# A change to a kernel

A Trainium2 kernel in raw Bass. Each change is traced through the code before it is run; then its result is given, and at the end why.

## The inputs

The reference program's inputs, by name, type and shape:

~~~text
L0_attn_x: float32 [8, 1024, 128]
L0_attn_Qw: float32 [128, 128]
L0_attn_Kw: float32 [128, 128]
L0_attn_Vw: float32 [128, 128]
L0_ffn_Wg: float32 [16, 128]
L0_ffn_bias_corr: float32 [16]
L0_ffn_W1: float32 [16, 64, 128]
L0_ffn_W2: float32 [16, 128, 64]
L0_ffn_Ws1: float32 [128, 128]
L0_ffn_Ws2: float32 [128, 128]
~~~

## The kernel

This version passes the check below. Parts that the changes do not touch are left out, as marked.

~~~python
# ... lines 1 to 5 stand in the diff
F32 = mybir.dt.float32
F32R = mybir.dt.float32r
BF16 = mybir.dt.bfloat16
F16 = mybir.dt.float16
I32 = mybir.dt.int32
ALU = mybir.AluOpType
ACT = mybir.ActivationFunctionType
AX = mybir.AxisListType
P = 128
# ... lines 15 to 19 left out
ROUTE_EPS = 1e-20
ABSENT = -3.0e38
PICKED = 3.4028234663852886e38
# ... lines 23 to 29 stand in the diff
        self.var_done = sem(tag + "var_done")
        self.rstd_done = sem(tag + "rstd_done")
        self.shift_done = sem(tag + "shift_done")
# ... lines 33 to 41 left out
        self.sig_done = sem(tag + "sig_done")
# ... lines 43 to 60 left out
        self.res_done = sem(tag + "res_done")
class AttentionSems:
    def __init__(self, sem):
# ... lines 64 to 68 left out
        self.zhi_done = sem("a_zhi_done")
        self.zlo_done = sem("a_zlo_done")
        self.q_done = sem("a_q_done")
# ... lines 72 to 78 stand in the diff
        self.plo_done = sem("a_plo_done")
        self.pT_in = [sem(f"a_pT_in{r}") for r in range(4)]
        self.z16hi_done = sem("a_z16hi_done")
        self.z16lo_done = sem("a_z16lo_done")
        self.mix_done = sem("a_mix_done")
        self.uT_done = sem("a_uT_done")
# ... lines 85 to 87 left out
def macaron_kernel(nc, x, Qw, Kw, Vw, Wg, bias_corr, W1, W2, Ws1, Ws2, out):
    B, S, D = x.shape
    E, I, _ = W1.shape
    NT = B * S // P
    TG = 4
    GT = TG * P
    NG = NT // TG
    F = E * I + Ws1.shape[0]
    NCH = F // P
    NC = E * I // P
    QT = S // P
    EG = E // N_GRP
    UN = 2
    AHEAD = 4
# ... lines 102 to 105 left out
    PR = 4
# ... lines 107 to 111 left out
    with ExitStack() as ctx:
        def sb(name, shape, dt=F32):
            return ctx.enter_context(nc.sbuf_tensor(name, shape, dt))
        def sem(name):
            return ctx.enter_context(nc.semaphore(name))
# ... lines 117 to 127 left out
        EP = P // TG
# ... lines 129 to 132 left out
        m_f = sb("m_f", [P, P])
# ... lines 134 to 148 left out
        a_mv = sb("a_mv", [P, QT, 2])
# ... lines 150 to 171 left out
        wb = sb("wb", [P, UN, NC, GT])
        s_sb = sb("s_sb", [P, RING, GT])
        shared = sb("shared", [P, PR * S])
        shared_r = sb("shared_r", [P, 2 * RING * GT], F32R)
        g_f = shared[:, 0:RING * GT].rearrange("p (r n) -> p r n", r=RING)
        g_hi = shared_r[:, 0:RING * GT].rearrange("p (r n) -> p r n", r=RING)
# ... lines 178 to 190 stand in the diff
        prob = s_sb[:, 0:AHEAD, :].rearrange("p r n -> p (r n)").rearrange("p (r n) -> p r n", r=PF)
        HQ = QT // 2
        prob16 = shared[:].bitcast(F16).rearrange("p (r k s n) -> p r k s n", r=PR, k=QT, s=2)
        pT16 = [w_raw[:, 0:HQ * HQ * P].bitcast(F16).rearrange("p (k s q) -> p k s q", k=HQ, s=2),
                wb[:, 1].rearrange("p c n -> p (c n)")[:, 0:QT * HQ * P].bitcast(F16).rearrange("p (k s q) -> p k s q", k=QT, s=2)]
        uT = s_sb[:, AHEAD:AHEAD + 2, :]
        psum = ctx.enter_context(nc.psum_tensor("psum", [P, 8, 512], F32))
        up_ps = [psum[:, b, :] for b in range(HB)]
        o_ps = [psum[:, 3, :], psum[:, 4, :]]
        tr_ps = psum[:, 5, :]
        lg_ps = psum[:, 6, 0:P]
        strips_ps = psum[:, 6, 2 * P:3 * P]
# ... lines 203 to 209 stand in the diff
                ends = itertools.accumulate((TG * E,) * 5 + (TG * N_GRP,) * 2 + (E, 2 * TG, TG))
                cut = [home[:, a:b] for a, b in itertools.pairwise((0, *ends))]
                per_tile = lambda ap: ap.rearrange("p (t e) -> p t e", t=TG)
                self.inv, self.root, self.choice, self.masked = (per_tile(ap) for ap in cut[0:4])
                self.beats = cut[4].rearrange("p (t g j) -> p t g j", t=TG, g=N_GRP)
                self.top_sum = cut[5]
                self.gscore = per_tile(cut[6])
                self.bias = cut[7]
# ... lines 218 to 225 stand in the diff
        x_rest = sem("x_rest")
        wg_in, bias_in, w1_in, w2_in, small_in = sem("wg_in"), sem("bias_in"), sem("w1_in"), sem("w2_in"), sem("small_in")
        const_done, self_done = sem("const_done"), sem("const_self")
        wgT_done, wgT_copied = sem("wgT_done"), sem("wgT_copied")
        wt_done, wt_hi, wt_lo = sem("wt_done"), sem("wt_hi"), sem("wt_lo")
        m_done, m_copied, m_hi_done, m_ready = sem("m_done"), sem("m_copied"), sem("m_hi_done"), sem("m_ready")
        stored = sem("stored")
        FF = [FfnSems(sem, "f0_"), FfnSems(sem, "f1_")]
        AT = AttentionSems(sem)
        def wait(eng, s, value):
            if not (isinstance(value, int) and value <= 0):
                eng.wait_ge(s, value)
# ... lines 238 to 241 left out
        def _(sp):
# ... lines 243 to 255 left out
            def prob_transpose(b, t):
                half, q0 = t // HQ, (t % HQ) * P
                sp.wait_ge(AT.plo_done, QT * b + t + 1)
                wait(sp, AT.mix_done, 4 * (b - 1) + t // 2 + 1)
                sp.dma_start_transpose(pT16[half].rearrange("p k s q -> p (k s) q")[:, 0:2 * (t + 1), q0:q0 + P],
                                       prob16[:, t % PR].rearrange("p k s n -> p (k s n)")[:, 0:2 * P * (t + 1)]).then_inc(AT.pT_in[t % PR], 16)
            def ffn(phase):
# ... lines 263 to 267 left out
                def spread(n, u):
                    sp.wait_ge(F.w_stored, 16 * (n + 1))
                    if phase == 1 and isinstance(n, int) and n < UN:
                        if n == 0:
                            sp.wait_ge(FF[0].s_done, NG * NCH)
                        else:
                            sp.wait_ge(AT.mix_done, 4 * B)
                    if not (isinstance(n, int) and n < 2):
                        sp.wait_ge(F.s_done, NCH * (n - 2) + NC)
                    for half in range(2):
                        cs = slice(half * NC // 2, (half + 1) * NC // 2)
                        for e in range(P // I):
                            src = scratch[phase, bass.ds(n, 1)].rearrange("n (c e) t -> (n e) c t", e=P // I)[e:e + 1, cs, :]
                            sp.dma_start(wb[e * I:(e + 1) * I, u, cs], src.broadcast_to([I, NC // 2, GT])).then_inc(F.w_loaded[u][half], 16)
                def store(g):
                    sp.wait_ge(F.res_done, g + 1)
# ... lines 284 to 309 left out
        def _(pool):
# ... lines 311 to 320 left out
            def inv_std(S_, n, var, out_, readers):
# ... lines 322 to 324 left out
                nc.gpsimd.tensor_tensor(out_, var, neg_half[:, 0:out_.shape[1]], ALU.pow).then_inc(S_.rstd_done, 1)
            def attention_inv(b):
                inv_std(AT, b, a_mv[:, :, 1], a_rstd[:], [(AT.zn_done, 2 * b)])
            def ffn(F):
# ... lines 329 to 332 left out
                def lo_part(m, j):
# ... lines 334 to 336 left out
                    nc.gpsimd.tensor_tensor(g_lo[:, j % RING, :], g_f[:, j % RING, :], g_hi[:, j % RING, :].bitcast(F32),
                                            ALU.subtract).then_inc(F.glo_done, 1)
                def x_lo_part(g, u):
                    pool.wait_ge(F.xhi_done, g + 1)
                    nc.gpsimd.tensor_tensor(x_lo[:, u, :], x_f[:, u, :], x_hi[:, u, :].bitcast(F32),
                                            ALU.subtract).then_inc(F.xlo_done, 1)
# ... lines 343 to 380 left out
                def body(i, last):
                    for u in range(UN):
                        g = i * UN + u
                        for c in range(NCH):
# ... lines 385 to 389 left out
                            if last and F is FF[0] and j == 4:
                                attention_inv(0)
                            if not (last and j + AHEAD >= UN * NCH):
                                lo_part(i * (UN * NCH) + j + AHEAD, (j + AHEAD) % (UN * NCH))
                def run():
                    body(0, False)
                    with pool.Fori(1, NG // UN - 1) as i:
                        body(i, False)
                    body(NG // UN - 1, True)
# ... lines 399 to 420 stand in the diff
            start0()
            run0()
            attention(start_behind1)
# ... lines 424 to 426 left out
        def _(sc):
            copy = lambda o, i, scale=1.0: nc.scalar.activation(o, i, ACT.Copy, scale=scale)
# ... lines 429 to 433 left out
            def normalise(F, g, t):
                if t == 0:
                    sc.wait_ge(F.shift_done, g + 1)
                    wait(sc, F.xnT_done, g)
                ins = nc.scalar.activation(xn[:, t, :], x_sb[:, bass.ds(g * TG + t, 1), :].rearrange("p t d -> p (t d)"),
                                           ACT.Identity, bias=shift[:, t:t + 1], scale=rstd[:, t:t + 1])
                if t == TG // 2 - 1:
                    ins.then_inc(F.xn_done, 1)
                if t == TG - 1:
                    ins.then_inc(F.xn2_done, 1)
            def ffn(F, phase):
                def x_copy(g, u, src):
# ... lines 446 to 448 left out
                    copy(x_f[:, u, :], src).then_inc(F.xf_done, 1)
                def x_hi_copy(g, u):
# ... lines 451 to 454 left out
                    copy(x_hi[:, u, :], x_f[:, u, :]).then_inc(F.xhi_done, 1)
                def lgT_copy(g):
                    sc.wait_ge(F.lgT_done, g - PREP + 2)
                    wait(sc, F.lg_done, g)
                    copy(lgT[:], strips_ps).then_inc(F.lgT_copied, 1)
                def sigmoid_of_strips(g, u, src):
                    sc.wait_ge(F.lg_done, g + 1)
                    wait(sc, F.wsum_done, g - 1)
                    nc.scalar.activation(scores[:, u], src.rearrange("p (t e) -> p t e", t=TG)[:, :, 0:E],
                                         ACT.Sigmoid).then_inc(F.sig_done, 1)
                def sigmoid(g, u, src, by_exp=False):
                    sc.wait_ge(F.lg_done, g + 1)
                    wait(sc, F.wsum_done, g - 1)
                    nc.scalar.activation(scores[:, u].rearrange("p t e -> p (t e)"), src[:, 0:TG * E],
                                         ACT.Exp if by_exp else ACT.Sigmoid, scale=-1.0 if by_exp else 1.0).then_inc(F.sig_done, 1)
                def wT_copy(g, src):
                    sc.wait_ge(F.scwT_done, g + 1)
                    wait(sc, F.w_stored, 16 * g)
                    copy(wT[:], src[0:E * TG, 0:P]).then_inc(F.wT_done, 1)
                def oT_copy(g, u):
                    sc.wait_ge(F.down_done, NCH * (g + 1))
                    wait(sc, F.oTr_done, g)
                    copy(oT[:], o_ps[u]).then_inc(F.oT_copied, 1)
# ... lines 478 to 486 left out
                def opening():
                    first_half(0)
                    sc.wait_ge(wgT_done, 1)
                    copy(wgT[:, 0:E], lg_ps[:, 0:E]).then_inc(wgT_copied, 1)
# ... lines 491 to 550 left out
                def run(first_extra, last_extra):
# ... lines 552 to 554 left out
                    body(NG // UN - 1, False, True, last_extra)
                def close():
                    oT_copy(NG - 1, (NG - 1) % UN)
                return opening, start, lead, run, close
            def attention(close_ffn, start_ffn, lead_ffn):
                A = AT
                def z_hi_copy(b, u, half, src):
                    sc.wait_ge(A.t_done, 2 * b + half + 1)
                    copy(z_hi[:, u, half * 512:half * 512 + 512], src).then_inc(A.zhi_done, 1)
                def q_hi_copy(b, u, half, src):
                    sc.wait_ge(A.q_done, 2 * b + half + 1)
                    copy(q_hi[u][:, half * 512:half * 512 + 512], src).then_inc(A.qhi_done, 1)
# ... lines 567 to 589 stand in the diff
                    if k == 11:
                        z_hi_copy(0, 0, 1, u_ps[0])
                    if k == 13:
                        q_hi_copy(0, 0, 0, misc_ps)
                def run():
                    for b in range(B):
                        u = b % UN
                        for t in range(QT):
                            if t == 0 and b == 0:
# ... lines 599 to 619 stand in the diff
                    start_ffn(16)
                    for r in range(2):
                        sc.wait_ge(A.pT_in[r], 16 * 2 * B)
# ... lines 623 to 628 left out
            def weights_hi(w):
# ... lines 630 to 632 left out
                if w < 2:
                    copy(flat(w1_hi, w), src).then_inc(wt_hi, 1)
                elif w < 4:
                    for n, c in enumerate(WHOLE):
                        if c // 4 == w - 2:
                            copy(w2_f[:, n, :], src[:, (c % 4) * P:(c % 4 + 1) * P])
                    copy(flat(w2_hi, w - 2), src).then_inc(wt_hi, 1)
                else:
                    copy(w1_hi[:, NC, :], src[:, 0:P])
                    copy(w2_hi[:, NC, :], src[:, P:2 * P])
                    copy(qkT[:].rearrange("p c n -> p (c n)"), src[:, 2 * P:4 * P]).then_inc(wt_hi, 1)
# ... lines 644 to 650 stand in the diff
            opening0, _, _, run0, close0 = ffn(FF[0], 0)
            _, start1, lead1, run1, close1 = ffn(FF[1], 1)
            opening0()
# ... lines 654 to 659 left out
        def _(v):
# ... lines 661 to 663 left out
            nc.vector.memset(cand[:, :, E:E + 4], ABSENT).then_inc(FF[0].stat, 1)
            nc.vector.memset(scw[:, E:, :], 0.0).then_inc(FF[0].stat, 1)
            n_const = 2
            v.wait_ge(FF[0].stat, n_const)
            def weights_lo(w):
# ... lines 669 to 671 left out
                if w < 2:
                    tt(flat(w1_lo, w), src, f32(flat(w1_hi, w)), ALU.subtract).then_inc(wt_lo, 1)
                elif w < 4:
                    tt(flat(w2_lo, w - 2), src, f32(flat(w2_hi, w - 2)), ALU.subtract).then_inc(wt_lo, 1)
                else:
                    tt(w1_lo[:, NC, :], src[:, 0:P], f32(w1_hi[:, NC, :]), ALU.subtract)
                    tt(w2_lo[:, NC, :], src[:, P:2 * P], f32(w2_hi[:, NC, :]), ALU.subtract).then_inc(wt_lo, 1)
# ... lines 679 to 688 left out
            def norm_eps(S_, n, mv_, tiles, base, out_, scale=1.0):
                v.wait_ge(S_.stat, base + (n + 1) * (2 * tiles))
                nc.vector.tensor_scalar(out_, mv_[:, 0:tiles, 1], LN_EPS, scale, ALU.add, ALU.mult).then_inc(S_.var_done, 1)
            def ffn(F, phase):
# ... lines 693 to 697 left out
                def bias_copy(tiles):
                    nc.vector.tensor_copy(tiles.bias, bias_bc[:]).then_inc(F.bias_done, 1)
                def norm_shift(g):
# ... lines 701 to 703 left out
                    nc.vector.scalar_tensor_tensor(shift[:], home(g, PREP).mv[:, :, 0], -1.0, rstd[:, 0:TG],
                                                   ALU.mult, ALU.mult).then_inc(F.shift_done, 1)
                def stats(g, tiles):
                    norm_stats(F, bn, g * TG, tiles)
                def mean(g):
                    wait(v, F.shift_done, g)
                    norm_mean(F, g, bn, home(g, PREP).mv, TG, base)
                    norm_eps(F, g, home(g, PREP).mv, TG, base, var)
                def normalise(g, t):
                    v.wait_ge(F.shift_done, g + 1)
                    wait(v, F.xnT_done, g)
                    ins = nc.vector.tensor_scalar(xn[:, t, :], x_sb[:, bass.ds(g * TG + t, 1), :].rearrange("p t d -> p (t d)"),
                                                  rstd[:, t:t + 1], shift[:, t:t + 1], ALU.mult, ALU.add)
                    if t == TG - 1:
                        ins.then_inc(F.xn2_done, 1)
                def route(g, u, part):
# ... lines 720 to 723 left out
                    def do(ins):
                        ins.then_inc(F.route, 1)
# ... lines 726 to 838 left out
                def gate(i, c, m, j, u):
# ... lines 840 to 844 left out
                    if c < NC:
                        ins = nc.vector.scalar_tensor_tensor(s_, h_, 0.0, wb[:, u, c, :], ALU.max, ALU.mult)
                    else:
                        ins = nc.vector.tensor_scalar(s_, h_, 0.0, None, ALU.max)
# ... lines 849 to 887 left out
                def start(k):
# ... lines 889 to 902 left out
                    if phase == 0 and k == 17:
                        v.wait_ge(m_hi_done, 1)
                        tt(m_lo[:], m_f[:], f32(m_hi[:]), ALU.subtract).then_inc(m_ready, 1)
# ... lines 906 to 933 left out
                def run(first_extra, last_extra):
# ... lines 935 to 939 left out
                    body(NG // UN - 1, False, True, last_extra)
                def close():
                    residual(NG - 1)
                return opening, start, lead, run, close
            def attention(close_ffn, start_ffn, lead_ffn):
                A = AT
                def z_lo_part(b, u, half, src):
                    v.wait_ge(A.zhi_done, 2 * b + half + 1)
                    cs = slice(half * 512, half * 512 + 512)
                    tt(z_lo[:, u, cs], src, f32(z_hi[:, u, cs]), ALU.subtract).then_inc(A.zlo_done, 1)
                def q_lo_part(b, u, half, src):
                    v.wait_ge(A.qhi_done, 2 * b + half + 1)
                    cs = slice(half * 512, half * 512 + 512)
# ... lines 953 to 969 stand in the diff
                    for t in range(half * HQ, (half + 1) * HQ):
                        ins = nc.vector.tensor_scalar(zn[:, t, :], x_sb[:, bass.ds(b * QT + t, 1), :].rearrange("p t d -> p (t d)"),
                                                      a_mv[:, t, 0:1], a_rstd[:, t:t + 1], ALU.subtract, ALU.mult)
                    ins.then_inc(A.zn_done, 1)
                def finish(b, u, half):
                    v.wait_ge(A.exp_done, QT * b + (half + 1) * HQ)
                    nc.vector.reciprocal(rinv[:, half, :], rsum[:, u, half * HQ:(half + 1) * HQ]).then_inc(A.rinv_done, 1)
                    v.wait_ge(A.out_done, 2 * b + half + 1)
                    v.wait_ge(A.rinv_done, 2 * b + half + 1)
                    for t in range(HQ):
                        xs = x_sb[:, bass.ds(b * QT + half * HQ + t, 1), :].rearrange("p t d -> p (t d)")
                        ins = nc.vector.scalar_tensor_tensor(xs, misc_ps[:, t * P:(t + 1) * P], rinv[:, half, t:t + 1], xs,
                                                             ALU.mult, ALU.add)
                    ins.then_inc(A.fin_done, 1)
                def begin(k):
                    if k == 0:
                        v.wait_ge(FF[0].res_done, S // GT)
                        stats(0, 0)
                    if k == 1:
                        stats(0, 1)
                    if k == 2:
                        mean(0)
# ... lines 992 to 1000 stand in the diff
                        z_lo_part(0, 0, 1, u_ps[0])
                    if k == 14:
                        q_lo_part(0, 0, 0, misc_ps)
                def run():
                    for b in range(B):
                        u = b % UN
                        for t in range(QT):
                            row_max(b, t, u)
# ... lines 1009 to 1038 stand in the diff
                        lead_ffn(c)
                def end(k):
                    if k == 0:
                        finish(B - 1, (B - 1) % UN, 1)
                return begin, run, end
            opening0, _, _, run0, close0 = ffn(FF[0], 0)
            _, start1, lead1, run1, close1 = ffn(FF[1], 1)
# ... lines 1046 to 1052 left out
        def _(pe):
            mm = nc.tensor.matmul
# ... lines 1055 to 1058 left out
            def weights_transpose(w):
# ... lines 1060 to 1071 left out
                for c, src in enumerate(srcs):
                    ins = nc.tensor.transpose(dst[:, c * P:(c + 1) * P], src, ident[:])
                ins.then_inc(wt_done, 1)
            def attention_matrix():
                mm(o_ps[1][:, 0:P], qkT[:, 0, :], qkT[:, 1, :], start=True, stop=True).then_inc(m_done, 1)
            def ffn(F, phase):
                def xn_transpose(g, dst):
                    pe.wait_ge(F.xn_done, g + 1)
                    pe.wait_ge(F.xn2_done, g + 1)
                    for t in range(TG):
                        ins = nc.tensor.transpose(dst[:, t * P:(t + 1) * P], xn[:, t, :], ident[:])
                    ins.then_inc(F.xnT_done, 1)
                def logits(g, u, dst, wT_copied=0):
                    pe.wait_ge(F.xf_done, g + 1)
                    wait(pe, F.sig_done, g)
                    wait(pe, F.wT_done, wT_copied)
                    for t in range(TG):
                        ins = mm(dst[:, t * E:(t + 1) * E], x_f[:, u, t * P:(t + 1) * P], wgT[:, 0:E], start=True, stop=True)
                    ins.then_inc(F.lg_done, 1)
                def logit_strips(g, u, wT_copied):
                    pe.wait_ge(F.xf_done, g + 1)
                    wait(pe, F.sig_done, g)
                    wait(pe, F.wT_done, wT_copied)
                    for t in range(TG):
                        ins = mm(strips_ps[t * EP:(t + 1) * EP, :], wgT[:], x_f[:, u, t * P:(t + 1) * P], start=True, stop=True)
                    ins.then_inc(F.lgT_done, 1)
# ... lines 1098 to 1100 left out
                def w_transpose(g, dst, sigmoids=0):
                    pe.wait_ge(F.scw_done, g + 1)
                    wait(pe, F.sig_done, sigmoids)
# ... lines 1104 to 1121 left out
                def o_transpose(g, copied):
# ... lines 1123 to 1125 left out
                    for t in range(TG):
                        ins = nc.tensor.transpose(tr_ps[:, t * P:(t + 1) * P], oT[:, t * P:(t + 1) * P], ident[:])
                    ins.then_inc(F.oTr_done, 1)
                def opening():
# ... lines 1130 to 1155 left out
                    pe.wait_ge(m_copied, 2)
                    lead(AHEAD - 1)
                def start(k):
                    for n in range(PREP):
                        if k == (2, 4, 10, 17)[n]:
                            wait(pe, F.sig_done, (0, 1, 2, 3)[n])
# ... lines 1162 to 1165 left out
                    if k == 12:
                        pe.wait_ge(F.sig_done, 3)
# ... lines 1168 to 1172 left out
                def body(i, first, last, extra):
                    for u in range(UN):
                        g = i * UN + u
                        for c in range(NCH):
# ... lines 1177 to 1190 left out
                            if c == 7 and not last:
                                wait(pe, F.xf_done, g + PREP)
                                wait(pe, F.res_done, g)
# ... lines 1194 to 1204 left out
            def attention(close_ffn, start_ffn, lead_ffn):
                A = AT
                N1 = FF[1]
                def z_transpose(b, u, half, dst):
                    pe.wait_ge(A.zn_done, 2 * b + half + 1)
                    for t in range(HQ):
                        ins = nc.tensor.transpose(dst[:, t * P:(t + 1) * P], zn[:, half * HQ + t, :], ident[:])
                    ins.then_inc(A.t_done, 1)
                def q_product(b, u, half, dst):
                    pe.wait_ge(A.zlo_done, 2 * b + half + 1)
                    cs = slice(half * 512, half * 512 + 512)
                    split3(dst, m_hi[:], m_lo[:], z_hi[:, u, cs], z_lo[:, u, cs]).then_inc(A.q_done, 1)
# ... lines 1217 to 1222 stand in the diff
                    qs = slice(t * P, (t + 1) * P)
                    for c0 in range(0, w, 512):
                        c1 = min(c0 + 512, w)
# ... lines 1226 to 1246 stand in the diff
                    for t in range(HQ):
                        ins = mm(misc_ps[:, t * P:(t + 1) * P], uT[:, half, t * P:(t + 1) * P], vw[:], start=True, stop=True)
                    ins.then_inc(A.out_done, 1)
                def begin(k):
                    if k == 8:
                        z_transpose(0, 0, 0, misc_ps)
                    if k == 10:
                        z_transpose(0, 0, 1, u_ps[0])
                    if k == 12:
                        q_product(0, 0, 0, misc_ps)
                    if k == 16:
                        pe.wait_ge(FF[0].s_done, NG * NCH)
                        score(0, 0, 0)
                    if k == 17:
                        score(0, 1, 0)
                        q_product(0, 0, 1, q_ps)
                def run():
                    pe.wait_ge(m_ready, 1)
                    for b in range(B):
                        u = b % UN
                        for t in range(QT):
                            if b > 0 or t > 1:
# ... lines 1269 to 1310 stand in the diff
                    if k == 0:
                        values(B - 1, 1)
                    if k == 1:
                        pe.wait_ge(A.fin_done, 2 * B)
                return begin, run, end
            opening0, _, _, run0, close0 = ffn(FF[0], 0)
            _, start1, lead1, run1, close1 = ffn(FF[1], 1)
# ... lines 1318 to 1341 left out
~~~

## The check

Each version is built for the chip and then run in the instruction-level simulator with its race detector on. The run must end, and the outputs must be finite and agree with the reference within bounds. A version can fail by a data race, a semaphore race, a deadlock, NaN or inf, wrong values, a read of memory that it has not written, or a refusal by the build. The simulator fills memory that was never written with NaN and refuses most reads of bytes that still belong to an earlier tile.

## Change 1, to the kernel above

~~~diff
--- before.py
+++ after.py
@@ -1,5 +1,4 @@
 import itertools
-import math
 from contextlib import ExitStack
 import concourse.bass as bass
 from concourse import mybir
@@ -23,7 +22,7 @@
 RSQRT_GUESS = 0x5f3759df
 MASKED = -1.0e30
 Z_SCALE = 2.0 ** 11
-PROB_SHIFT = 15 * math.log(2.0)
+PROB_SCALE = 2.0 ** 15
 class FfnSems:
     def __init__(self, sem, tag):
         self.stat = sem(tag + "stat")
@@ -72,7 +71,6 @@
         self.qhi_done = sem("a_qhi_done")
         self.qlo_done = sem("a_qlo_done")
         self.sc_done = sem("a_sc_done")
-        self.raw_max_done = sem("a_raw_max_done")
         self.max_done = sem("a_max_done")
         self.exp_done = sem("a_exp_done")
         self.phi_done = sem("a_phi_done")
@@ -178,13 +176,14 @@
         g_lo = shared_r[:, RING * GT:].rearrange("p (r n) -> p r n", r=RING)
         oT = sb("oT", [P, GT])
         zn = sb("zn", [P, QT, D])
-        zn16 = sb("zn16", [P, UN, 2, QT, D], F16)
+        zn16_own = sb("zn16", [P, 2, 2, QT, D], F16)
+        zn16_wb = wb[:, 0].rearrange("p c n -> p (c n)")[:, 0:QT * D].bitcast(F16).rearrange("p (s t d) -> p s t d", s=2, t=QT)
+        zn16 = [zn16_own[:, 0], zn16_own[:, 1], zn16_wb]
         z_hi = sb("z_hi", [P, UN, S], F32R)
         z_lo = sb("z_lo", [P, UN, S], F32R)
         q_hi = [x_hi[:].rearrange("p u n -> p (u n)"), shared_r[:, 0:S]]
         q_lo = [x_lo[:].rearrange("p u n -> p (u n)"), shared_r[:, S:2 * S]]
         nmax = sb("nmax", [P, UN, QT])
-        raw_max = sb("raw_max", [P, QT])
         rsum = sb("rsum", [P, UN, QT])
         rinv = sb("rinv", [P, 2, QT // 2])
         PF = 2
@@ -203,7 +202,7 @@
         wT_ps = psum[:, 6, P:2 * P]
         v_ps = psum[:, 7, :]
         sc_ps = [psum[:, 0:2, :].rearrange("p a n -> p (a n)"), psum[:, 2:4, :].rearrange("p a n -> p (a n)")]
-        next_ps = psum[:, 5, :]
+        spare_ps = psum[:, 5, :]
         misc_ps = psum[:, 6, :]
         class RouteTiles:
             def __init__(self, home):
@@ -218,8 +217,13 @@
                 self.mv = per_tile(cut[8])
                 self.wsum = cut[9]
         on_sb, on_ps = RouteTiles(rt_sb[:]), RouteTiles(v_ps)
-        q_ps, z_ps = psum[:, 1, :], psum[:, 3, :]
+        q_ps = psum[:, 1, :]
         u_ps = [psum[:, 7, :], psum[:, 4, :]]
+        def prep_ps(b, half):
+            if b == 1:
+                return (misc_ps, u_ps[0])[half], (misc_ps, u_ps[0])[half]
+            z_home = psum[:, 1 + 2 * half, :]
+            return z_home, spare_ps if half == 0 and b < B - 1 else z_home
         wt_ps = [psum[:, b, :] for b in (0, 1, 3, 4, 2)]
         N_SETS = len(wt_ps)
         x_in = [sem(f"x_in{g}") for g in range(4)]
@@ -399,22 +403,27 @@
                 return start, start_behind, lead, run
             def attention(start_behind):
                 A = AT
-                def z16_lo(b, u, half):
+                def z16_lo(b, half):
                     pool.wait_ge(A.z16hi_done, 2 * b + half + 1)
                     ts = slice(half * HQ, (half + 1) * HQ)
-                    nc.gpsimd.tensor_tensor(zn16[:, u, 1, ts, :], zn[:, ts, :], zn16[:, u, 0, ts, :], ALU.subtract).then_inc(A.z16lo_done, 1)
+                    z16 = zn16[b % 3]
+                    nc.gpsimd.tensor_tensor(z16[:, 1, ts, :], zn[:, ts, :], z16[:, 0, ts, :], ALU.subtract).then_inc(A.z16lo_done, 1)
                 def prob_lo(b, t):
                     pool.wait_ge(A.phi_done, QT * b + t + 1)
                     whole = prob[:, t % PF, 0:(t + 1) * P].rearrange("p (k n) -> p k n", n=P)
                     nc.gpsimd.tensor_tensor(prob16[:, t % PR, 0:t + 1, 1, :], whole, prob16[:, t % PR, 0:t + 1, 0, :],
-                                            ALU.subtract).then_inc(A.plo_done, 1)
+                                                   ALU.subtract).then_inc(A.plo_done, 1)
                 for b in range(B):
                     for t in range(QT):
-                        if t < 2:
-                            z16_lo(b, b % UN, t)
+                        if b == 0 and t < 2:
+                            z16_lo(b, t)
+                        if b == 0 and t == 2:
+                            attention_inv(1)
+                        if t == 5 and b + 2 < B:
+                            attention_inv(b + 2)
                         prob_lo(b, t)
-                        if t == 2 and b + 1 < B:
-                            attention_inv(b + 1)
+                        if t in ((2, 3) if b > 0 else (4, 5)) and b + 1 < B:
+                            z16_lo(b + 1, t % 2)
                         start_behind(b, t)
             start0, _, _, run0 = ffn(FF[0])
             _, start_behind1, lead1, run1 = ffn(FF[1])
@@ -567,23 +576,24 @@
                 def uT_copy(b, half):
                     sc.wait_ge(A.mix_done, 4 * b + 2 * half + 2)
                     wait(sc, A.out_done, 2 * (b - 1) + half + 1)
-                    copy(uT[:, half, :], u_ps[half], scale=1.0 / Z_SCALE).then_inc(A.uT_done, 1)
+                    copy(uT[:, half, :], u_ps[half], scale=1.0 / (Z_SCALE * PROB_SCALE)).then_inc(A.uT_done, 1)
                 def exp(b, t, u):
                     m = QT * b + t
                     sc.wait_ge(A.max_done, m + 1)
                     wait(sc, A.plo_done, m + 1 - PF)
                     w = (t + 1) * P
-                    nc.scalar.activation(prob[:, t % PF, 0:w], sc_ps[t % 2][:, 0:w], ACT.Exp, bias=nmax[:, u, t:t + 1], scale=Z_SCALE ** -2,
+                    nc.scalar.activation(prob[:, t % PF, 0:w], sc_ps[t % 2][:, 0:w], ACT.Exp, bias=nmax[:, u, t:t + 1],
                                          accum_out=rsum[:, u, t:t + 1]).then_inc(A.exp_done, 1)
                 def prob_hi(b, t):
                     sc.wait_ge(A.exp_done, QT * b + t + 1)
                     wait(sc, A.pT_in[t % PR], 16 * (2 * b + t // PR))
-                    copy(prob16[:, t % PR, 0:t + 1, 0, :], prob[:, t % PF, 0:(t + 1) * P].rearrange("p (k n) -> p k n", n=P)).then_inc(A.phi_done, 1)
-                def z16_hi(b, u, half):
+                    copy(prob16[:, t % PR, 0:t + 1, 0, :], prob[:, t % PF, 0:(t + 1) * P].rearrange("p (k n) -> p k n", n=P),
+                         scale=PROB_SCALE).then_inc(A.phi_done, 1)
+                def z16_hi(b, half):
                     sc.wait_ge(A.zn_done, 2 * b + half + 1)
-                    wait(sc, A.mix_done, 4 * (b - 1))
+                    wait(sc, A.mix_done, 4 * (b - 2))
                     ts = slice(half * HQ, (half + 1) * HQ)
-                    copy(zn16[:, u, 0, ts, :], zn[:, ts, :]).then_inc(A.z16hi_done, 1)
+                    copy(zn16[b % 3][:, 0, ts, :], zn[:, ts, :]).then_inc(A.z16hi_done, 1)
                 def begin(k):
                     if k == 8:
                         z_hi_copy(0, 0, 0, misc_ps)
@@ -599,21 +609,22 @@
                                 close_ffn()
                             exp(b, t, u)
                             prob_hi(b, t)
-                            if t < 2:
-                                z16_hi(b, u, t)
                             if t == 0 and b == 0:
                                 q_hi_copy(b, u, 1, q_ps)
+                            if t < 2 and b == 0:
+                                z16_hi(b, t)
                             if t == 1 and b > 0:
                                 uT_copy(b - 1, 0)
-                                z_hi_copy(b, u, 1, z_ps)
-                            if t == 3 and b > 0:
-                                q_hi_copy(b, u, 1, q_ps)
                             if t == 6 and b > 0:
                                 uT_copy(b - 1, 1)
-                            if t == 6 and b + 1 < B:
-                                z_hi_copy(b + 1, 1 - u, 0, next_ps)
-                            if t == 7 and b + 1 < B:
-                                q_hi_copy(b + 1, 1 - u, 0, next_ps)
+                            if b + 1 < B:
+                                z_at, z16_at, q_at = ((0, 1), (2, 3), (3, 4)) if b > 0 else ((3, 4), (4, 5), (5, 6))
+                                if t in z_at:
+                                    z_hi_copy(b + 1, 1 - u, z_at.index(t), prep_ps(b + 1, z_at.index(t))[0])
+                                if t in q_at:
+                                    q_hi_copy(b + 1, 1 - u, q_at.index(t), prep_ps(b + 1, q_at.index(t))[1])
+                                if t in z16_at:
+                                    z16_hi(b + 1, z16_at.index(t))
                             if b >= B - UN:
                                 start_ffn((b - (B - UN)) * QT + t)
                     uT_copy(B - 1, 0)
@@ -644,7 +655,7 @@
             def attention_matrix():
                 copy(identb[:], ident[:]).then_inc(m_copied, 1)
                 sc.wait_ge(m_done, 1)
-                copy(m_f[:], o_ps[1][:, 0:P], scale=float(D) ** -0.5).then_inc(m_copied, 1)
+                copy(m_f[:], o_ps[1][:, 0:P], scale=float(D) ** -0.5 * Z_SCALE ** -2).then_inc(m_copied, 1)
                 sc.wait_ge(m_copied, 2)
                 copy(m_hi[:], m_f[:]).then_inc(m_hi_done, 1)
             sc.wait_ge(const_done, 4)
@@ -953,17 +964,14 @@
                     tt(q_lo[u][:, cs], src, f32(q_hi[u][:, cs]), ALU.subtract).then_inc(A.qlo_done, 1)
                 def row_max(b, t, u):
                     v.wait_ge(A.sc_done, QT * b + t + 1)
-                    nc.vector.tensor_reduce(raw_max[:, t:t + 1], sc_ps[t % 2][:, 0:(t + 1) * P], AX.X, ALU.max,
-                                            negate=True).then_inc(A.raw_max_done, 1)
-                    v.wait_ge(A.raw_max_done, QT * b + t + 1)
-                    nc.vector.tensor_scalar(nmax[:, u, t:t + 1], raw_max[:, t:t + 1], Z_SCALE ** -2, PROB_SHIFT, ALU.mult, ALU.add
-                                            ).then_inc(A.max_done, 1)
+                    nc.vector.tensor_reduce(nmax[:, u, t:t + 1], sc_ps[t % 2][:, 0:(t + 1) * P], AX.X, ALU.max,
+                                            negate=True).then_inc(A.max_done, 1)
                 def stats(b, half):
                     norm_stats(A, a_bn, b * QT, range(half * HQ, (half + 1) * HQ))
                 def mean(b):
                     wait(v, A.zn_done, 2 * b)
                     norm_mean(A, b, a_bn, a_mv, QT, 0)
-                def normalise(b, u, half):
+                def normalise(b, half):
                     v.wait_ge(A.rstd_done, b + 1)
                     wait(v, A.t_done, 2 * (b - 1) + half + 1)
                     wait(v, A.z16lo_done, 2 * (b - 1) + half + 1)
@@ -992,9 +1000,9 @@
                     if k == 3:
                         norm_eps(A, 0, a_mv, QT, 0, a_mv[:, :, 1], scale=Z_SCALE ** -2)
                     if k == 6:
-                        normalise(0, 0, 0)
+                        normalise(0, 0)
                     if k == 8:
-                        normalise(0, 0, 1)
+                        normalise(0, 1)
                     if k == 9:
                         z_lo_part(0, 0, 0, misc_ps)
                     if k == 12:
@@ -1009,30 +1017,37 @@
                             if t == 0 and b == 0:
                                 close_ffn()
                                 v.wait_ge(FF[0].res_done, NG)
-                            if t < 2 and b + 1 < B:
-                                stats(b + 1, t)
+                            if t == 0 and b > 1:
+                                finish(b - 2, u, 1)
+                            if t == 0 and b == 0:
+                                stats(1, 0)
+                                stats(1, 1)
                             if t == 1 and b == 0:
                                 q_lo_part(b, u, 1, q_ps)
-                            if t == 2 and b > 0:
-                                z_lo_part(b, u, 1, z_ps)
-                            if t == 2 and b + 1 < B:
-                                mean(b + 1)
-                                norm_eps(A, b + 1, a_mv, QT, 0, a_mv[:, :, 1], scale=Z_SCALE ** -2)
+                                mean(1)
+                                norm_eps(A, 1, a_mv, QT, 0, a_mv[:, :, 1], scale=Z_SCALE ** -2)
+                            if t in (2, 3) and b == 0:
+                                normalise(1, t - 2)
                             if t == 3 and b > 0:
-                                q_lo_part(b, u, 1, q_ps)
-                            if t == 4 and b > 0:
                                 finish(b - 1, 1 - u, 0)
-                            if t in (4, 5) and b + 1 < B:
-                                normalise(b + 1, 1 - u, t - 4)
-                            if t == 6 and b + 1 < B:
-                                z_lo_part(b + 1, 1 - u, 0, next_ps)
-                            if t == 7 and b + 1 < B:
-                                q_lo_part(b + 1, 1 - u, 0, next_ps)
-                            if t == 7 and b > 0:
-                                finish(b - 1, 1 - u, 1)
+                            if b + 1 < B:
+                                z_at, q_at = ((1, 2), (3, 4)) if b > 0 else ((4, 5), (6, 7))
+                                if t in z_at:
+                                    z_lo_part(b + 1, 1 - u, z_at.index(t), prep_ps(b + 1, z_at.index(t))[0])
+                                if t in q_at:
+                                    q_lo_part(b + 1, 1 - u, q_at.index(t), prep_ps(b + 1, q_at.index(t))[1])
+                            if b + 2 < B:
+                                if t in (2, 4):
+                                    stats(b + 2, t // 2 - 1)
+                                if t == 5:
+                                    mean(b + 2)
+                                    norm_eps(A, b + 2, a_mv, QT, 0, a_mv[:, :, 1], scale=Z_SCALE ** -2)
+                                if t in (6, 7):
+                                    normalise(b + 2, t - 6)
                             if b >= B - UN:
                                 start_ffn((b - (B - UN)) * QT + t)
                     b, u = B - 1, (B - 1) % UN
+                    finish(b - 1, 1 - u, 1)
                     start_ffn(16)
                     finish(b, u, 0)
                     for c in range(AHEAD):
@@ -1217,6 +1232,8 @@
                 def score(b, t, u):
                     if t % HQ == 0:
                         pe.wait_ge(A.qlo_done, 2 * b + t // HQ + 1)
+                    if t in (HQ, HQ + 1) and 0 < b < B - 1:
+                        pe.wait_ge(A.qlo_done, 2 * b + 2 + t - HQ + 1)
                     wait(pe, A.exp_done, QT * b + t - 1)
                     dst = sc_ps[t % 2]
                     w = (t + 1) * P
@@ -1226,21 +1243,24 @@
                         ins = split3(dst[:, c0:c1], q_hi[u][:, qs], q_lo[u][:, qs], z_hi[:, u, c0:c1], z_lo[:, u, c0:c1],
                                      stop=(c1 < w))
                     mm(dst[:, t * P:w], identb[:], maskb[:], start=False, stop=True).then_inc(A.sc_done, 1)
-                def mix(b, u, pair):
+                def mix(b, pair, part=None):
                     half, first = pair // 2, 2 * pair
-                    for t in (first, first + 1):
-                        pe.wait_ge(A.pT_in[t % PR], 16 * (2 * b + t // PR + 1))
-                    if pair == 0:
-                        pe.wait_ge(A.z16lo_done, 2 * b + 2)
-                    wait(pe, A.uT_done, 2 * (b - 1) + half + 1)
+                    if part != 1:
+                        for t in (first, first + 1):
+                            pe.wait_ge(A.pT_in[t % PR], 16 * (2 * b + t // PR + 1))
+                        if pair == 0:
+                            pe.wait_ge(A.z16lo_done, 2 * b + 2)
+                        wait(pe, A.uT_done, 2 * (b - 1) + half + 1)
+                    z16 = zn16[b % 3]
                     end = (first % HQ + 2) * P
-                    for k in range(first + 2):
+                    for k in range(HQ if part == 1 else 0, HQ if part == 0 else first + 2):
                         q0 = (first % HQ) * P + max(0, k - first) * P
                         out_, p_hi, p_lo = u_ps[half][:, q0:end], pT16[half][:, k, 0, q0:end], pT16[half][:, k, 1, q0:end]
-                        mm(out_, zn16[:, u, 0, k, :], p_hi, start=(k == 0), stop=False)
-                        mm(out_, zn16[:, u, 0, k, :], p_lo, start=False, stop=False)
-                        ins = mm(out_, zn16[:, u, 1, k, :], p_hi, start=False, stop=(k == first + 1))
-                    ins.then_inc(A.mix_done, 1)
+                        mm(out_, z16[:, 0, k, :], p_hi, start=(k == 0), stop=False)
+                        mm(out_, z16[:, 0, k, :], p_lo, start=False, stop=False)
+                        ins = mm(out_, z16[:, 1, k, :], p_hi, start=False, stop=(k == first + 1))
+                    if part != 0:
+                        ins.then_inc(A.mix_done, 1)
                 def values(b, half):
                     pe.wait_ge(A.uT_done, 2 * b + half + 1)
                     wait(pe, A.fin_done, 2 * b + half)
@@ -1269,42 +1289,42 @@
                                 score(b, t, u)
                             if t == 0 and b == 0:
                                 close_ffn()
-                            if t == 0 and b > 0:
-                                mix(b - 1, 1 - u, 0)
-                                mix(b - 1, 1 - u, 1)
-                            if t == 1 and b > 0:
-                                pe.wait_ge(A.exp_done, QT * b)
-                                z_transpose(b, u, 1, z_ps)
-                            if t == 2 and b > 0:
-                                mix(b - 1, 1 - u, 2)
-                            if t == 3 and b > 0:
-                                values(b - 1, 0)
-                                q_product(b, u, 1, q_ps)
-                            if t == 5 and b > 0:
-                                mix(b - 1, 1 - u, 3)
-                            if t == 6 and b + 1 < B:
-                                if b == 0:
-                                    pe.wait_ge(FF[0].res_done, NG)
-                                if b == B - 2:
-                                    pe.wait_ge(N1.sig_done, 2)
-                                z_transpose(b + 1, 1 - u, 0, next_ps)
-                            if t == 7 and b + 1 < B:
-                                q_product(b + 1, 1 - u, 0, next_ps)
-                            if t == 7 and b > 0:
-                                values(b - 1, 1)
+                            if b + 1 < B:
+                                z_at, q_at = ((0, 1), ()) if b > 0 else ((3, 4), (5, 6))
+                                if t in z_at:
+                                    if b == 0 and t == 3:
+                                        pe.wait_ge(FF[0].res_done, NG)
+                                    wait(pe, A.exp_done, QT * b + t - 1 if b > 0 else 0)
+                                    z_transpose(b + 1, 1 - u, z_at.index(t), prep_ps(b + 1, z_at.index(t))[0])
+                                if t in q_at:
+                                    q_product(b + 1, 1 - u, q_at.index(t), prep_ps(b + 1, q_at.index(t))[1])
+                            if b > 0:
+                                if t == 0:
+                                    mix(b - 1, 0)
+                                    mix(b - 1, 1)
+                                if t == 2:
+                                    mix(b - 1, 2)
+                                if t == 3:
+                                    values(b - 1, 0)
+                                if t in (4, 5):
+                                    mix(b - 1, 3, t - 4)
+                                if t == 7:
+                                    values(b - 1, 1)
+                            if b > 0 and b + 1 < B and t in (2, 3):
+                                q_product(b + 1, 1 - u, t - 2, prep_ps(b + 1, t - 2)[1])
                             if b >= B - UN:
                                 start_ffn((b - (B - UN)) * QT + t)
                     b, u = B - 1, (B - 1) % UN
-                    mix(b, u, 0)
-                    mix(b, u, 1)
+                    mix(b, 0)
+                    mix(b, 1)
                     pe.wait_ge(A.exp_done, QT * B)
                     lead_ffn(0)
-                    mix(b, u, 2)
+                    mix(b, 2)
                     lead_ffn(1)
                     values(b, 0)
                     start_ffn(16)
                     lead_ffn(2)
-                    mix(b, u, 3)
+                    mix(b, 3)
                     start_ffn(17)
                     lead_ffn(AHEAD - 1)
                 def end(k):
~~~

### Trace

1. Hunks in order.
- Constants: PROB_SHIFT becomes `PROB_SCALE = 2.0 ** 15`; `math` goes.
- Semaphore `raw_max_done` and buffer `raw_max` go.
- `zn16` becomes three slots: two own, and one inside `wb[:, 0]`.
- PSUM: `next_ps` becomes `spare_ps` (bank 5), `z_ps` goes, `prep_ps` picks banks 6/7, 1/3 or 5.
- Pool: `z16_lo` per `b % 3`, `attention_inv` moved, `prob_lo` re-indented only.
- Scalar: `uT_copy` scale, `exp` without a scale, `prob_hi` with a scale, `z16_hi` wait, new positions; `m_f` scale.
- Vector: `row_max` reduced to one instruction, `stats`/`mean`/`normalise`/`finish` moved.
- Tensor: `score` gets an extra wait, `mix` may be split, `z_transpose`/`q_product` moved.

2. z carries 2^11: `norm_eps` multiplies the variance by `Z_SCALE ** -2`, and the power of minus one half inverts that. Scores therefore carried 2^22, formerly removed in `exp`. Now `scale=float(D) ** -0.5 * Z_SCALE ** -2` removes it in m. Each score is now plain, and `nmax` is minus its maximum. The mask is added unscaled; -1e30 still drives exp to 0. This part agrees.

3. `row_max`. The old pair needed `raw_max_done` between the two Vector instructions. One `tensor_reduce` now writes `nmax[:, u, t:t + 1]` and raises `max_done` itself, and `exp` waits on `max_done` m+1. Is the old reader of that slot finished? It is `exp(b-2, t)`. `score(b, t)` waits for `exp_done` QT*b+t-1, far past it, and `row_max` waits for that score. Closed.

4. Probabilities. Formerly the bias held +15 ln 2, so `prob`, `rsum` and both fp16 halves carried 2^15, and the final multiplication by 1/rsum cancelled it. Now the row maximum of `prob` is 1, and `rsum` is a plain sum. `prob_hi` writes hi = fp16(2^15 * prob) through `scale=PROB_SCALE`. At prob = 1 that is 32768, finite in fp16.

5. Does `prob_lo` use the same scale? It is still `nc.gpsimd.tensor_tensor(prob16[..., 1, :], whole, prob16[..., 0, :], ALU.subtract)`, with `whole = prob[:, t % PF, 0:(t + 1) * P]`. `whole` is the unscaled exp output; no line multiplies it. For prob = 1, lo = 1 - 32768 = -32767, which fp16 (step 16 here) rounds to -32768. For prob = 0.25, hi = 8192 and lo = 0.25 - 8192, rounded to -8192. The low half should be a tiny rounding remainder of 2^15 * prob; instead it is nearly minus the high half.

6. Following that through `mix`: the sum is z_hi*hi + z_hi*lo + z_lo*hi. hi + lo is about prob plus a rounding error of order 2^-11 of hi, so the first two terms nearly cancel; the third is a small correction. `uT_copy` then divides by `Z_SCALE * PROB_SCALE`, expecting 2^15 * prob. With the first row (t = 0, one key, prob = 1), hi + lo = 0 and u is only the z_lo term, about 2^-11 of z or less, while the intended u is z itself. `finish` multiplies by rinv = 1 and adds to x. The attention branch almost vanishes in every row, though everything stays finite.

7. Slot in `wb[:, 0]`. QT*D floats bitcast to F16 give 2*QT*D elements, shaped (2, QT, D): consistent. The reuse wait `mix_done` 4*(b-2) covers the last user b-3 with four pairs each. The fresh suspicion is `spread(0, 0)` of phase 1, which writes `wb[:, 0]` after waiting only for `w_stored` and `FF[0].s_done`. With eight batches the slot serves b = 2 and b = 5 and is read by `mix(5, ...)` until b = 6, t = 5. The SP queue may supply the order: `prob_transpose(6, 6)` waits `mix_done` 4*5+3+1 = 24, all of batch 5. Whether the spread comes after it on that queue stands in lines left out. Open, not a finding.

8. PSUM homes. For batch b+1 ≥ 2, z half 0 goes to bank 1 at t=0, with `exp_done` ≥ QT*b-1, so `exp(b-1, 6)`, the last reader of banks 0-1, is done; `score(b, 0)` is 128 wide and stays in bank 0. Half 1 goes to bank 3 at t=1 with `exp_done` ≥ QT*b, covering `exp(b-1, 7)`. `score(b, 4)` is 640 wide and enters bank 1; it waits `qlo_done` 2b+3, after both halves of the half-0 chain are read. `score(b, 5)` enters bank 3 and waits 2b+4. For b = B-1 nothing is prepared. Closed by those waits.

9. Does that new wait stall the engines? For a middle batch, PE at t=2 and t=3 issues `q_product`, needing z_lo parts that Vector issues at t=1 and 2. `q_hi_copy` comes on Scalar at t=3, 4 and `q_lo_part` on Vector at t=3, 4. `score(b, 4)` needs only the t=3 part, and `score(b, 5)` the t=4 part, which follows `row_max(b, 4)`. No cycle appears. `values(b-1, 0)` at t=3 waits `fin_done` 2(b-1), met by `finish(b-2, u, 1)` at Vector t=0.

10. `rsum` after that move: `finish(b-2, u, 1)` reads `rsum[:, u, HQ:]` at t=0 of b, and `exp(b, 4)` overwrites it only after `row_max(b, 4)`, which Vector issues after `finish` has waited on `rinv_done`. Closed.

11. The split of `mix`, pair 3: part 0 runs k = 0..3 without an increment, part 1 runs k = 4..7 with it. `start` holds only at k=0 and the waits sit in part 0, ahead on the same in-order matmul queue. `mix_done` still counts four per batch. `u_ps[1]` is bank 4, which no `prep_ps` choice uses between the parts.

12. Weighing. The certain fault, on every schedule and every row, is step 5: the high half is scaled by 2^15 and the subtraction that forms the low half is not, so the two cancel and the attention contribution collapses to a small residue. Values remain finite, and no wait is involved. The only race suspected, on `wb[:, 0]`, rests on unseen lines. The forecast is finite outputs that disagree with the reference.

Verdict before the run: it gives wrong values (chance of passing: 3 in 100).

### Result

The version failed with a data race.

~~~text
PsumBankConflict: PSUM bank conflict (core 0): PE WRITE(psum) and the earlier Activation READ(psum) both use PSUM bank 7, partitions 0-31, and nothing orders them: the earlier instruction is Activation instruction #474 and engine PE is only synchronized with Activation instructions through #472.
Prior Instruction I-1695 : ACT Activation wait:S[a_q_done]>=4 out=[dt.float32r@shared_r_set+512:[[6144, 128], [1, 512]]] in=[dt.float32@psum_set+3584:[[4096, 128], [1, 512]], 0, 1, 0] func=ActivationFunctionType.Copy  update:S[a_qhi_done]++1
Current Instruction I-6260 :  PE Matmult wait:S[a_z16lo_done]>=2 out=[dt.float32@psum_set+3584:[[4096, 128], [1, 256]]] in=[dt.float16@w_raw_set:[[4608, 128], [1, 256]], dt.float16@zn16_set:[[4096, 128], [1, 128]]] start_tensor_calc=True stop_tensor_calc=False tile_size=(128, 128) tile_position=(0, 0) 
~~~

## Trying a fix

The message pairs PE's first `mix(0, 0)` matmul into bank 7, waiting `z16lo_done` 2, with the earlier Activation `q_hi_copy` of batch 1, half 1, waiting `q_done` 4. Change 1 made `prep_ps(1, 1)` return `u_ps[0]`, bank 7. The q copy is issued at b = 0, t = 6, and Vector's `q_lo_part` reads the bank again at t = 7. At b = 1, t = 0, `score` waits only for `qlo_done` 3, half 0, and `exp_done` 7, issued before the q copy; `mix(0, 0)` has no `uT_done` wait. Count 4 is first awaited by `score(1, 4)`. PE needs `qlo_done` 4 before `mix(0, 0)`; since `q_lo_part` waits for `qhi_done` 4, one wait covers both readers. Bank 6 is covered by count 3, banks 1 and 3 by the waits in `score`. Separately, step 5's unscaled `whole` in `prob_lo` needs `PROB_SCALE`.

~~~diff
--- before.py
+++ after.py
@@ -412,6 +412,6 @@
                     pool.wait_ge(A.phi_done, QT * b + t + 1)
                     whole = prob[:, t % PF, 0:(t + 1) * P].rearrange("p (k n) -> p k n", n=P)
-                    nc.gpsimd.tensor_tensor(prob16[:, t % PR, 0:t + 1, 1, :], whole, prob16[:, t % PR, 0:t + 1, 0, :],
-                                                   ALU.subtract).then_inc(A.plo_done, 1)
+                    nc.gpsimd.scalar_tensor_tensor(prob16[:, t % PR, 0:t + 1, 1, :], whole, PROB_SCALE, prob16[:, t % PR, 0:t + 1, 0, :],
+                                                   ALU.mult, ALU.subtract).then_inc(A.plo_done, 1)
                 for b in range(B):
                     for t in range(QT):
@@ -1301,4 +1301,6 @@
                             if b > 0:
                                 if t == 0:
+                                    if b == 1:
+                                        pe.wait_ge(A.qlo_done, 4)
                                     mix(b - 1, 0)
                                     mix(b - 1, 1)
~~~

The fourth `qlo_done` increment comes from Vector at b = 0, t = 7, behind work PE has already issued, so the wait orders both bank 7 readers without a cycle. The low half becomes the remainder of 2^15 * prob, which matches `uT_copy`. Remaining risks are a build refusal of `scalar_tensor_tensor` on Pool and the open question of step 7, whether `spread` overwrites `wb[:, 0]` too early. Neither looks more likely than a pass. Chance of passing: 74 in 100.

The patched version was refused by the build.

~~~text
ValueError: I-730: Engine Pool is invalid for TensorScalarPtr instruction. Must be DVE. A scalar_tensor_tensor runs only on the Vector engine (DVE), and the compiler refuses the program. Use nc.vector.scalar_tensor_tensor
  line 313, in macaron_kernel: @block.gpsimd
  line 432, in _: attention(start_behind1)
  line 424, in attention: prob_lo(b, t)
  line 414, in prob_lo: nc.gpsimd.scalar_tensor_tensor(prob16[:, t % PR, 0:t + 1, 1, :], whole, PROB_SCALE, prob16[:, t % PR, 0:t + 1, 0, :],
~~~

### A second try, on top of the first

The first try's reading of both faults is not refuted, but its patch fell short: the build stopped before any simulation, so the bank 7 wait is still untested. The message places instruction I-730 at `prob_lo`. The patch used `nc.gpsimd.scalar_tensor_tensor` there to multiply `whole` by `PROB_SCALE` and subtract at once, and the build accepts that form only on the Vector engine. Pool can keep its former `tensor_tensor` subtraction if `whole` already carries 2^15. Scalar can supply this: after `exp_done` it multiplies `prob` in place and raises a new semaphore, and the high copy waits for that and needs no scale. `phi_done` then hands Pool the scaled values. `rsum` stays unscaled, as `uT_copy` expects. Moving `prob_lo` to Vector would put new waits into that engine's crowded order.

~~~diff
--- before.py
+++ after.py
@@ -74,4 +74,5 @@
         self.max_done = sem("a_max_done")
         self.exp_done = sem("a_exp_done")
+        self.scaled_done = sem("a_scaled_done")
         self.phi_done = sem("a_phi_done")
         self.plo_done = sem("a_plo_done")
@@ -412,6 +413,6 @@
                     pool.wait_ge(A.phi_done, QT * b + t + 1)
                     whole = prob[:, t % PF, 0:(t + 1) * P].rearrange("p (k n) -> p k n", n=P)
-                    nc.gpsimd.scalar_tensor_tensor(prob16[:, t % PR, 0:t + 1, 1, :], whole, PROB_SCALE, prob16[:, t % PR, 0:t + 1, 0, :],
-                                                   ALU.mult, ALU.subtract).then_inc(A.plo_done, 1)
+                    nc.gpsimd.tensor_tensor(prob16[:, t % PR, 0:t + 1, 1, :], whole, prob16[:, t % PR, 0:t + 1, 0, :],
+                                            ALU.subtract).then_inc(A.plo_done, 1)
                 for b in range(B):
                     for t in range(QT):
@@ -587,7 +588,9 @@
                 def prob_hi(b, t):
                     sc.wait_ge(A.exp_done, QT * b + t + 1)
+                    whole = prob[:, t % PF, 0:(t + 1) * P]
+                    copy(whole, whole, scale=PROB_SCALE).then_inc(A.scaled_done, 1)
                     wait(sc, A.pT_in[t % PR], 16 * (2 * b + t // PR))
-                    copy(prob16[:, t % PR, 0:t + 1, 0, :], prob[:, t % PF, 0:(t + 1) * P].rearrange("p (k n) -> p k n", n=P),
-                         scale=PROB_SCALE).then_inc(A.phi_done, 1)
+                    sc.wait_ge(A.scaled_done, QT * b + t + 1)
+                    copy(prob16[:, t % PR, 0:t + 1, 0, :], whole.rearrange("p (k n) -> p k n", n=P)).then_inc(A.phi_done, 1)
                 def z16_hi(b, half):
                     sc.wait_ge(A.zn_done, 2 * b + half + 1)
~~~

Scaling by a power of two is exact, so hi plus lo again forms 2^15 * prob. The in-place pass follows `exp_done`; the slot's earlier Pool reader is covered by the `plo_done` wait in `exp`. The new semaphore takes the place of the deleted `raw_max_done`, and its wait concerns Scalar's own preceding work, so it cannot deadlock. The bank 7 wait remains as argued. The open risk is `spread` on `wb[:, 0]` or another hidden order. Chance of passing: 77 in 100.

The patched version passed the check.

The run confirms that the two patches together satisfy the check; the patched version was not run on a chip. The `qlo_done` wait cures the conflict in bank 7, and the scaled `prob` cures step 5's mismatch. Given up is the single scaled copy in `prob_hi`: each tile now takes one more Scalar pass and a wait for that pass to finish. That wait holds Scalar for a moment, but it cannot deadlock. The overlap of `mix(0, 0)` with the two readers of bank 7 was the fault itself, so ordering them gives up nothing that was allowed.

## Why change 1 failed

The rule that decides the case, from the Trainium skill's PSUM page, is that accesses of two engines to one bank and quadrant need an order between them. By that page a chip collision raises an error and corrupts the read; q could also be overwritten first.

Before the change these lines needed no such wait. The halves of batch 1 used `next_ps`, `z_ps` and `q_ps`, banks 5, 3 and 1, which `mix` does not write.

For the second fault the rule is arithmetic: a low half is a remainder only if it is subtracted at the scale of its high half. Before the change `prob` itself carried 2^15, so both halves did.

The trace in hindsight. Step 8 went wrong. It checks the PSUM homes for z and q only "For batch b+1 ≥ 2" and never visits `if b == 1:`, though step 1 had listed banks 6 and 7. Step 11 clears "`u_ps[1]` is bank 4, which no `prep_ps` choice uses between the parts" and leaves `u_ps[0]` unasked. Counting `qlo_done` in front of `mix(0, 0)` would have given 3 where 4 is needed. Step 12's claim that the only suspected race is on `wb[:, 0]` shows the same gap.

Steps 4 to 6 hold from the printed code, but the wrong values were never seen in a run: the bank conflict ended the first check, a build refusal the second, and the patched version no longer has the mismatch. The suspicion of step 7 raised no report in the passing run, which left `spread` as it was; the lines that would settle its place in the SP queue are left out.

To carry over. When a change gives a PSUM bank a second use, run every branch that picks the bank, special first batches included, and check that the next access by another engine is ordered after the last one, by its own wait or through a chain of waits; where a semaphore gives that order, compare the count waited for with the last user's increment.
